# A change to a kernel

A Trainium2 kernel in Tile for eight cores. Each change is traced through the code before it is run; then its result is given, and at the end why.

## The inputs

From the reference program:

~~~python
kernel_name = 'mk_seq_postln_d1_jaxref_r8_c4c50a'
~~~

The reference program's inputs, by name, type and shape, before any split over the cores:

~~~text
L0_attn_x: bfloat16 [2, 1024, 256]
L0_attn_w_aq: bfloat16 [4, 4, 256, 128]
L0_attn_w_ak: bfloat16 [4, 256, 128]
L0_attn_w_av: bfloat16 [4, 256, 128]
L0_attn_w_ao: bfloat16 [4, 4, 128, 256]
L0_ffn_gate_w: bfloat16 [256, 64]
L0_ffn_bias: bfloat16 [64]
L0_ffn_w_gate: bfloat16 [64, 256, 96]
L0_ffn_w_up: bfloat16 [64, 256, 96]
L0_ffn_w_down: bfloat16 [64, 96, 256]
L0_ffn_ws_gate: bfloat16 [256, 96]
L0_ffn_ws_up: bfloat16 [256, 96]
L0_ffn_ws_down: bfloat16 [96, 256]
~~~

## The kernel

This version passes the check below.

~~~python
from contextlib import ExitStack
import numpy as np
import ml_dtypes
from concourse import mybir, bass
from concourse.kernels.custom_comms import mesh
F32 = mybir.dt.float32
F16 = mybir.dt.float16
BF = mybir.dt.bfloat16
A = mybir.AluOpType
AF = mybir.ActivationFunctionType
AX = mybir.AxisListType
G8 = [list(range(8))]
ET = mybir.EngineType
SCALE = float(128.0 ** -0.5)
def input_shard_spec():
    all3 = ("core_a", "core_b", "hbm")
    grp = ("core_b", "hbm")
    return {
        "L0_attn_x": ("core_a", None, None),
        "L0_attn_w_aq": (grp, None, None, None),
        "L0_attn_w_ak": (grp, None, None),
        "L0_attn_w_av": (grp, None, None),
        "L0_attn_w_ao": (grp, None, None, None),
        "L0_ffn_w_gate": (all3, None, None),
        "L0_ffn_w_up": (all3, None, None),
        "L0_ffn_w_down": (all3, None, None),
    }
def _bc(ap, d, n):
    shp = list(ap.shape)
    shp[d] = n
    return ap.broadcast_to(shp)
def _constants():
    bf = ml_dtypes.bfloat16
    pos = np.arange(1024, dtype=np.float32)[:, None]
    fr = np.power(np.float32(10000.0), -np.arange(64, dtype=np.float32) / np.float32(64))[None, :]
    ang = (pos * fr.astype(np.float32)).astype(np.float32)
    cos = np.cos(ang).astype(np.float32).T
    sin = np.sin(ang).astype(np.float32).T
    c = {}
    cs = np.stack([np.concatenate([cos, cos], 0), np.concatenate([-sin, sin], 0)], 1)
    c["cs0"] = np.ascontiguousarray(cs[:, :, 0:256]).reshape(128, 512)
    c["cs1"] = np.ascontiguousarray(cs[:, :, 256:512]).reshape(128, 512)
    c["cs2"] = np.ascontiguousarray(cs[:, :, 512:768]).reshape(128, 512)
    c["cs3"] = np.ascontiguousarray(cs[:, :, 768:1024]).reshape(128, 512)
    kk, rr_, ii = np.arange(128)[:, None, None], np.arange(8)[None, :, None], np.arange(16)[None, None, :]
    c["mask"] = np.tile(np.where(kk > ii * 8 + rr_, np.float32(-1e30), np.float32(0)).reshape(128, 128), (1, 4)).astype(bf)
    c["idf"] = np.eye(128, dtype=np.float32)
    c["idb"] = np.concatenate([np.eye(128), 0.25 * np.eye(128)], 1).astype(bf)
    k = np.arange(128)[:, None]
    m = np.arange(128)[None, :]
    c["tri"] = np.concatenate([k < m, k == m, np.ones((128, 128), bool)], 1).astype(np.float16)
    c["iota"] = np.tile(np.tile(np.arange(48) - 2047, 8)[None, :], (128, 1)).astype(np.float16)
    r = np.arange(8)
    p = np.arange(128)
    own = np.arange(2)[None, :, None] * 1024 + p[None, None, :] * 8 + r[:, None, None]
    c["own"] = np.tile(own.reshape(8, 1, 256), (1, 128, 1)).astype(np.float16)
    tid = np.arange(2)[None, None, :] * 1024 + p[:, None, None] * 8 + r[None, :, None]
    c["tid"] = tid.reshape(128, 16).astype(np.float16)
    sl = np.arange(3)[None, :] * 128 + p[:, None]
    c["sel8"] = (2.5 * (sl[:, :, None] // 48 == np.arange(8))).astype(np.float32).reshape(128, 24)
    return c
def _segments():
    out, j = [], 0
    for c in range(3):
        for e in range(8):
            a, b = max(e * 48, c * 128), min(e * 48 + 48, c * 128 + 128)
            if a < b:
                out.append((c, j, e, a - c * 128, b - a, a))
                j += 1
    return out
def _moe(tc, nc, sb, wk, outs, d):
    idh, hz = d["idh"], d["hz"]
    rr, gw, biasf, mhalf, idb, idf, tri, iota, tid, sel8, own = (d[k] for k in "rr gw biasf mhalf idb idf tri iota tid sel8 own".split())
    wsg, wsu, wsd, weg, weu, wed = (d[k] for k in "wsg wsu wsd weg weu wed".split())
    V, G, S, T = nc.vector, nc.gpsimd, nc.scalar, nc.tensor
    with tc.sbuf_pool(name="mo", bufs=1) as mo, tc.psum_pool(name="ps2", bufs=1) as ps, ExitStack() as es:
        es.enter_context(tc.manual_schedule(engines={ET.PE, ET.DVE, ET.Activation}))
        def psT(name, shape=(128, 512), dt=F32):
            return ps.tile(list(shape), dt, name=name, tag="T", bufs=2)
        def psG(name, shape=(128, 512), dt=F32):
            return ps.tile(list(shape), dt, name=name, tag="G", bufs=3)
        def psY(name, shape=(128, 512), dt=F32):
            return ps.tile(list(shape), dt, name=name, tag="Y", bufs=2)
        wps = ps.tile([128, 512], F32, name="wps")
        idr = idb
        def warm(n):
            for _ in range(n):
                T.matmul(wps[:], idr, wed_w, start=True, stop=True)
        wed_w = weg[:].rearrange("p e k f -> p (e k f)")[:, 0:512]
        z = sb.tile([128, 2, 256], F32, name="z")
        za = sb.tile([128, 2, 256], F32, name="za")
        zb = sb.tile([128, 256], F32, name="zb")
        V.tensor_tensor(out=za[:, 0, :], in0=rr[:, 0, :], in1=rr[:, 1, :], op=A.add)
        G.tensor_tensor(out=zb[:], in0=rr[:, 6, :], in1=rr[:, 7, :], op=A.add)
        V.tensor_tensor(out=za[:, 1, :], in0=rr[:, 4, :], in1=rr[:, 5, :], op=A.add)
        V.tensor_tensor(out=z[:, 0, :], in0=rr[:, 2, :], in1=rr[:, 3, :], op=A.add)
        V.tensor_tensor(out=z[:, 0, :], in0=z[:, 0, :], in1=za[:, 0, :], op=A.add)
        def stats(zt, b, tag):
            st = wk.tile([128, nc.vector.BN_STATS_DIM], F32, name="st")
            mv = sb.tile([128, nc.vector.BN_AGGR_DIM], F32, name="mv" + tag)
            ve = wk.tile([128, 1], F32, name="ve")
            rstd = sb.tile([128, 1], F32, name="rstd" + tag)
            V.bn_stats(out=st[:], in_=zt)
            V.bn_aggr(out=mv[:], in_=st[:])
            V.tensor_scalar(out=ve[:], in0=mv[:, 1:2], scalar1=1e-5, scalar2=None, op0=A.add)
            G.tensor_tensor(out=rstd[:], in0=ve[:], in1=mhalf[:, 0:1], op=A.pow)
            return mv, rstd
        zT = sb.tile([128, 2, 2, 128], F32, name="zT")
        warm(12)
        mvs = [stats(z[:, 0, :], 0, "a0")]
        V.tensor_tensor(out=z[:, 1, :], in0=zb[:], in1=za[:, 1, :], op=A.add)
        mvs.append(stats(z[:, 1, :], 1, "a1"))
        for b in range(2):
            pt = psT("zt", (128, 256))
            for k in range(2):
                T.transpose(pt[:, k * 128:(k + 1) * 128], z[:, b, k * 128:(k + 1) * 128], idf[:])
            S.copy(out=zT[:, b, :, :].rearrange("p k t -> p (k t)"), in_=pt[:])
        lgs = []
        for b in range(2):
            lg = psY("lg")
            for k in range(2):
                T.matmul(lg[:, 0:64], zT[:, b, k, :], gw[:, k, :], start=(k == 0), stop=(k == 1))
            lgs.append(lg)
        sc = sb.tile([128, 2, 64], F32, name="sc")
        for b in range(2):
            S.activation(out=sc[:, b, :], in_=lgs[b][:, 0:64], func=AF.Sigmoid, scale=mvs[b][1][:])
        x1h = sb.tile([128, 2, 256], F16, name="x1h")
        for b in range(2):
            V.tensor_scalar(out=x1h[:, b, :], in0=z[:, b, :], scalar1=mvs[b][0][:, 0:1], scalar2=mvs[b][1][:], op0=A.subtract, op1=A.mult)
        xaw = mo.tile([128, 8, 2, 265], F16, name="xaw")
        mesh.tile_mesh_allgather_device(tc, xaw[:, :, :, 0:256], x1h[:], "R p b m -> S p R b m", replica_groups=G8, stream="x")
        x1T = sb.tile([128, 2, 256], F16, name="x1T")
        pt = psG("x1t", (128, 2, 256), F16)
        for k in range(2):
            for b in range(2):
                T.transpose(pt[:, k, b * 128:(b + 1) * 128], x1h[:, b, k * 128:(k + 1) * 128], idh[:])
        S.copy(out=x1T[:], in_=pt[:])
        sil = wk.tile([128, 1], F32, name="sil")
        S.activation(out=sil[:], in_=mhalf[:, 0:1], func=AF.Silu)
        pg = psY("pg")
        pu = psY("pu")
        for k in range(2):
            T.matmul(pg[0:96, 0:256], wsg[:, k, :], x1T[:, k, :], start=(k == 0), stop=(k == 1))
        for k in range(2):
            T.matmul(pu[0:96, 0:256], wsu[:, k, :], x1T[:, k, :], start=(k == 0), stop=(k == 1))
        gsh = sb.tile([96, 256], F32, name="gsh")
        hs = sb.tile([96, 256], BF, name="hs")
        S.activation(out=gsh[:], in_=pg[0:96, 0:256], func=AF.Silu)
        warm(16)
        sbt = sb.tile([128, 2, 64], F32, name="sbt")
        g8 = sb.tile([128, 16, 8], F32, name="g8")
        sbg = sbt[:].rearrange("p b (g e) -> p (b g) e", g=8)
        for b in range(2):
            V.tensor_tensor(out=sbt[:, b, :], in0=sc[:, b, :], in1=biasf[:], op=A.add)
        for g in range(16):
            V.max(out=g8[:, g, :], in_=sbg[:, g, :])
        gs = sb.tile([128, 2, 8], F32, name="gs")
        V.tensor_tensor(out=gs[:].rearrange("p b g -> p (b g)").unsqueeze(2), in0=g8[:, :, 0:1], in1=g8[:, :, 1:2], op=A.add)
        gm = sb.tile([128, 2, 8], F32, name="gm")
        for b in range(2):
            V.max(out=gm[:, b, :], in_=gs[:, b, :])
        pen = sb.tile([128, 2, 8], F32, name="pen")
        V.tensor_tensor(out=pen[:], in0=gs[:], in1=_bc(gm[:, :, 3:4], 2, 8), op=A.is_lt)
        tmp = sb.tile([128, 2, 64], F32, name="tmp")
        V.scalar_tensor_tensor(out=tmp[:].rearrange("p b (g e) -> p (b g) e", g=8), in0=_bc(pen[:].rearrange("p b g -> p (b g)").unsqueeze(2), 2, 8), scalar=-1e30, in1=sbg, op0=A.mult, op1=A.add)
        tm = sb.tile([128, 2, 8], F32, name="tm")
        for b in range(2):
            V.max(out=tm[:, b, :], in_=tmp[:, b, :])
        sel = sb.tile([128, 8, 2, 8], F16, name="sel")
        V.tensor_tensor(out=sel[:].rearrange("p s b e -> p b s e"), in0=tmp[:].rearrange("p b (s e) -> p b s e", s=8), in1=_bc(_bc(tm[:, :, 5:6], 2, 8).unsqueeze(3), 3, 8), op=A.is_ge)
        sa = mo.tile([128, 8, 16], F16, name="sa")
        mesh.tile_mesh_alltoall_device(tc, sa[:], sel[:].rearrange("p s b e -> p s (b e)"), replica_groups=G8)
        wsl = sb.tile([128, 2, 64], F32, name="wsl")
        V.tensor_tensor(out=wsl[:].rearrange("p b (s e) -> p b s e", s=8), in0=sc[:].rearrange("p b (s e) -> p b s e", s=8), in1=sel[:].rearrange("p s b e -> p b s e"), op=A.mult)
        wsum = sb.tile([128, 2], F32, name="wsum")
        V.tensor_reduce(out=wsum[:].unsqueeze(2), in_=wsl[:], axis=AX.X, op=A.add)
        V.reciprocal(out=wsum[:], in_=wsum[:])
        wn = sb.tile([128, 8, 2, 8], F16, name="wn")
        V.tensor_tensor(out=wn[:].rearrange("p s b e -> p b s e"), in0=wsl[:].rearrange("p b (s e) -> p b s e", s=8), in1=_bc(_bc(wsum[:].unsqueeze(2), 2, 8).unsqueeze(3), 3, 8), op=A.mult)
        wa = mo.tile([128, 8, 16], F16, name="wa")
        mesh.tile_mesh_alltoall_device(tc, wa[:], wn[:].rearrange("p s b e -> p s (b e)"), replica_groups=G8, stream="w")
        L3, I1, ON = (tri[:, i * 128:(i + 1) * 128] for i in range(3))
        pp = psT("pp", (128, 8, 16))
        for k in range(8):
            T.matmul(pp[:, k:8, :], I1, sa[:, 0:8 - k, :], start=(k == 0), stop=False, skip_group_check=True)
        warm(1)
        tot = sb.tile([128, 16], F16, name="tot")
        with nc.allow_low_precision("counts up to 8 are exact in fp16"):
            V.tensor_reduce(out=tot[:].unsqueeze(2), in_=sa[:].rearrange("p r f -> p f r"), axis=AX.X, op=A.add)
        T.matmul(pp[:], L3, _bc(tot[:].unsqueeze(1), 1, 8), start=False, stop=False, skip_group_check=True)
        T.matmul(pp[:, :, 8:16], ON, _bc(tot[:, 0:8].unsqueeze(1), 1, 8), start=False, stop=True, skip_group_check=True)
        posm = sb.tile([128, 128, 2], F16, name="posm")
        V.scalar_tensor_tensor(out=posm[:], in0=_bc(sa[:].rearrange("p r f -> p (r f)").unsqueeze(2), 2, 2), scalar=-2048.0, in1=_bc(pp[:].rearrange("p r f -> p (r f)").unsqueeze(2), 2, 2), op0=A.mult, op1=A.add)
        G.tensor_copy(out=xaw[:, :, :, 264:265].rearrange("p r b o -> p (r b) o"), in_=tid[:].unsqueeze(2))
        G.tensor_copy(out=xaw[:, :, :, 256:264], in_=wa[:].rearrange("p r (b e) -> p r b e", b=2))
        gp = [psG("gp%d" % c) for c in range(3)]
        iov = iota[:].rearrange("p (e s o) -> p e s o", e=8, o=2)
        for a in range(16):
            selm = mo.tile([128, 8, 24, 2], F16, name="selm", bufs=4)
            V.tensor_tensor(out=selm[:], in0=_bc(posm[:, a * 8:a * 8 + 8, :].unsqueeze(2), 2, 24), in1=iov, op=A.is_equal)
            if a == 6:
                V.tensor_tensor(out=hs[:], in0=pu[0:96, 0:256], in1=gsh[:], op=A.mult)
            sf = selm[:].rearrange("p e s o -> p (e s o)")
            for c in range(3):
                T.matmul(gp[c][:, 0:265], sf[:, c * 128:(c + 1) * 128], xaw[:, a // 2, a % 2, :], start=(a == 0), stop=(a == 15))
        xg = sb.tile([128, 3, 256], F16, name="xg")
        S.copy(out=xg[:, 0, :], in_=gp[0][:, 0:256])
        V.tensor_copy(xg[:, 1, :], gp[1][:, 0:256])
        S.copy(out=xg[:, 2, :], in_=gp[2][:, 0:256])
        tslot = sb.tile([128, 3], F16, name="tslot")
        wm = sb.tile([128, 3, 8], F32, name="wm")
        wslot = sb.tile([128, 3], F32, name="wslot")
        for c in range(3):
            V.tensor_copy(tslot[:, c:c + 1], gp[c][:, 264:265])
        ta = mo.tile([128, 8, 3], F16, name="ta")
        mesh.tile_mesh_allgather_device(tc, ta[:], tslot[:], "R p f -> S p R f", replica_groups=G8, stream="w")
        xgT = sb.tile([128, 3, 2, 128], F16, name="xgT")
        warm(2)
        for c in range(3):
            pt = psT("xgt", (128, 2, 128), F16)
            for k in range(2):
                T.transpose(pt[:, k, :], xg[:, c, k * 128:(k + 1) * 128], idh[:])
            if c == 1:
                V.tensor_copy(xgT[:, c], pt[:])
            else:
                S.copy(out=xgT[:, c], in_=pt[:])
        for c in range(3):
            V.tensor_tensor(out=wm[:, c, :], in0=gp[c][:, 256:264], in1=sel8[:, c * 8:c * 8 + 8], op=A.mult)
        V.tensor_reduce(out=wslot[:].unsqueeze(2), in_=wm[:], axis=AX.X, op=A.add)
        taf = sb.tile([128, 24], F32, name="taf")
        ct = mo.tile([128, 3, 8, 256], BF, name="ct")
        def mk_ct(c, rs_):
            for r in rs_:
                V.tensor_scalar(out=ct[:, c, r, :], in0=own[:], scalar1=taf[:, r * 3 + c:r * 3 + c + 1], scalar2=None, op0=A.is_equal)
        pg, pu = psY("peg"), psY("peu")
        ge = sb.tile([96, 384], F32, name="ge")
        do = sb.tile([128, 3, 256], BF, name="do")
        da = mo.tile([128, 3, 8, 256], BF, name="da")
        def up(c):
            for (_, j, e, col, w, s0) in [x for x in _segments() if x[0] == c]:
                for wt, p in ((weg, pg), (weu, pu)):
                    for k in range(2):
                        T.matmul(p[0:96, s0:s0 + w], wt[:, e, k, :], xgT[:, c, k, col:col + w], start=(k == 0), stop=(k == 1))
            cs_ = slice(c * 128, c * 128 + 128)
            S.activation(out=ge[:, cs_], in_=pg[0:96, cs_], func=AF.Silu)
            for (_, j, e, col, w, s0) in [x for x in _segments() if x[0] == c]:
                V.tensor_tensor(out=hz[:, j, col:col + w], in0=pu[0:96, s0:s0 + w], in1=ge[:, s0:s0 + w], op=A.mult)
        def down(c):
            pd = psG("pd")
            sg = [x for x in _segments() if x[0] == c]
            for i, (_, j, e, col, w, s0) in enumerate(sg):
                T.matmul(pd[:, 0:256], hz[:, j, :], wed[:, e, :], start=(i == 0), stop=(i == len(sg) - 1))
            S.activation(out=do[:, c, :], in_=pd[:, 0:256], func=AF.Copy, scale=wslot[:, c:c + 1])
            mesh.tile_mesh_allgather_device(tc, da[:, c], do[:, c, :], "R p f -> S p R f", replica_groups=G8, stream="d%d" % c)
        warm(1)
        up(0)
        up(1)
        down(0)
        V.tensor_copy(taf[:], ta[:].rearrange("p r c -> p (r c)"))
        mk_ct(0, range(2))
        up(2)
        down(1)
        mk_ct(0, range(2, 8))
        down(2)
        mk_ct(1, range(8))
        mk_ct(2, range(8))
        warm(6)
        yp = [psY("y0"), psY("y1")]
        for b in range(2):
            T.matmul(yp[b][:, 0:256], hs[:, b * 128:(b + 1) * 128], wsd[:], start=True, stop=False)
            T.matmul(yp[b][:, 0:256], idh[:], x1h[:, b, :], start=False, stop=False)
        fin = sb.tile([128, 2, 256], BF, name="fin")
        fa = mo.tile([128, 2, 8, 256], BF, name="fa")
        ov = outs[0].rearrange("b (p r) m -> b p (r m)", r=8)
        for c in range(3):
            for b in range(2):
                for r in range(8):
                    T.matmul(yp[b][:, 0:256], ct[:, c, r, b * 128:(b + 1) * 128], da[:, c, r, :], start=False, stop=(c == 2 and r == 7))
        st2 = [stats(yp[b][:, 0:256], b, "b%d" % b) for b in range(2)]
        for b in range(2):
            mv, rstd = st2[b]
            V.tensor_scalar(out=fin[:, b, :], in0=yp[b][:, 0:256], scalar1=mv[:, 0:1], scalar2=rstd[:], op0=A.subtract, op1=A.mult)
            mesh.tile_mesh_allgather_device(tc, fa[:, b], fin[:, b, :], "R p f -> S p R f", replica_groups=G8, stream="d%d" % b)
            fv = fa[:, b].rearrange("p r m -> p (r m)")
            nc.sync.dma_start(out=ov[b, 0:64], in_=fv[0:64])
            nc.scalar.dma_start(out=ov[b, 64:128], in_=fv[64:128])
def kernel(tc, ins, outs):
    nc = tc.nc
    cd = {k: nc.inline_tensor(v, name="kc_" + k) for k, v in _constants().items()}
    x_in = ins["L0_attn_x"]
    wq_in, wk_in, wv_in, wo_in = (ins["L0_attn_w_" + s] for s in ("aq", "ak", "av", "ao"))
    with tc.sbuf_pool(name="sb", bufs=1) as sb, tc.sbuf_pool(name="wk", bufs=2) as wk, ExitStack() as att:
        at = att.enter_context(tc.sbuf_pool(name="at", bufs=1))
        ps = att.enter_context(tc.psum_pool(name="ps", bufs=1))
        def const(name, dt, eng, pool=None):
            tl = (pool or sb).tile([128, cd[name].shape[1]], dt, name="c_" + name)
            eng.dma_start(out=tl[:], in_=cd[name][:, :])
            return tl
        xn = at.tile([128, 8, 256], BF, name="xn")
        xv = x_in.rearrange("b (t p) m -> p (b t) m", p=128)
        wk_s = at.tile([128, 2, 128], BF, name="wk_s")
        wkr_s = at.tile([128, 2, 128], BF, name="wkr_s")
        wv_s = at.tile([128, 2, 128], BF, name="wv_s")
        wq_s = at.tile([128, 4, 2, 128], BF, name="wq_s")
        wqr_s = at.tile([128, 4, 2, 128], BF, name="wqr_s")
        pre = sb.tile([128, 1], F32, name="pre")
        nc.sync.dma_start(out=xn[:, 0:2, :], in_=xv[:, 0:2, :])
        idb2 = const("idb", BF, nc.scalar)
        idb, idq = idb2[:, 0:128], idb2[:, 128:256]
        nc.sync.dma_start(out=wk_s[:], in_=wk_in.rearrange("g (p k) d -> p (g k) d", k=2))
        cs = [const("cs0", F32, nc.scalar, at)]
        nc.sync.dma_start(out=wq_s[:], in_=wq_in.rearrange("g h (p k) d -> p (g h) k d", k=2))
        nc.sync.dma_start(out=wv_s[:], in_=wv_in.rearrange("g (p k) d -> p (g k) d", k=2))
        nc.sync.dma_start(out=xn[:, 2:4, :], in_=xv[:, 2:4, :])
        cs.append(const("cs1", F32, nc.sync, at))
        nc.sync.dma_start(out=xn[:, 4:8, :], in_=xv[:, 4:8, :])
        cs.append(const("cs2", F32, nc.sync, at))
        cs.append(const("cs3", F32, nc.sync, at))
        mask = const("mask", BF, nc.sync, at)
        idf = const("idf", F32, nc.sync)
        wo_s = at.tile([128, 4, 256], BF, name="wo_s")
        nc.sync.dma_start(out=wo_s[:], in_=wo_in.rearrange("g h d m -> d (g h) m"))
        gw_b = sb.tile([128, 2, 64], BF, name="gw_b")
        nc.sync.dma_start(out=gw_b[:], in_=ins["L0_ffn_gate_w"].rearrange("(k p) e -> p k e", p=128))
        bias_b = sb.tile([128, 64], BF, name="bias_b")
        nc.sync.dma_start(out=bias_b[:], in_=_bc(ins["L0_ffn_bias"][:].unsqueeze(0), 0, 128))
        tri = const("tri", F16, nc.sync)
        iota = const("iota", F16, nc.sync)
        tid = const("tid", F16, nc.sync)
        sel8 = const("sel8", F32, nc.sync)
        pid = nc.sync.partition_id()
        own = sb.tile([128, 256], F16, name="own")
        nc.sync.dma_start(out=own[:], in_=cd["own"][bass.ds(pid, 1), :, :].rearrange("r p f -> (r p) f"))
        wsg = sb.tile([128, 2, 96], BF, name="wsg")
        wsu = sb.tile([128, 2, 96], BF, name="wsu")
        wsd = sb.tile([96, 256], BF, name="wsd")
        nc.sync.dma_start(out=wsg[:], in_=ins["L0_ffn_ws_gate"].rearrange("(k p) f -> p k f", p=128))
        nc.sync.dma_start(out=wsu[:], in_=ins["L0_ffn_ws_up"].rearrange("(k p) f -> p k f", p=128))
        nc.sync.dma_start(out=wsd[:], in_=ins["L0_ffn_ws_down"][:, :])
        weg = sb.tile([128, 8, 2, 96], BF, name="weg")
        weu = sb.tile([128, 8, 2, 96], BF, name="weu")
        wed = sb.tile([96, 8, 256], BF, name="wed")
        nc.sync.dma_start(out=weg[:], in_=ins["L0_ffn_w_gate"].rearrange("e (k p) f -> p e k f", p=128))
        nc.sync.dma_start(out=weu[:], in_=ins["L0_ffn_w_up"].rearrange("e (k p) f -> p e k f", p=128))
        nc.sync.dma_start(out=wed[:], in_=ins["L0_ffn_w_down"].rearrange("e f m -> f e m"))
        gw = sb.tile([128, 2, 64], F32, name="gw")
        biasf = sb.tile([128, 64], F32, name="biasf")
        onem = sb.tile([128, 128], F32, name="onem")
        mhalf = sb.tile([128, 2], F32, name="mhalf")
        idh = sb.tile([128, 128], F16, name="idh")
        hz = sb.tile([96, 10, 128], BF, name="hz")
        rcs = sb.tile([128, 8, 4], F32, name="rcs")
        rs = sb.tile([128, 8, 256], F32, name="rs")
        rr = sb.tile([128, 8, 256], F32, name="rr")
        def psS(name, shape=(128, 512), dt=F32):
            return ps.tile(list(shape), dt, name=name, tag="S", bufs=4)
        def psT(name, shape=(128, 512), dt=F32):
            return ps.tile(list(shape), dt, name=name, tag="T", bufs=2)
        xT = at.tile([128, 2, 1024], BF, name="xT")
        xTp = at.tile([128, 2, 1024], BF, name="xTp")
        kh = at.tile([128, 8, 128], F16, name="kh")
        kl = at.tile([128, 8, 128], F16, name="kl")
        qh = at.tile([128, 8, 4, 128], F16, name="qh")
        ql = at.tile([128, 8, 4, 128], F16, name="ql")
        vv = at.tile([128, 8, 257], F16, name="vv")
        later = []
        ROPE_LAG = [1]
        def defer(n, f):
            later.append([n, f])
        wsrc = at.tile([128, 512], BF, name="wsrc")
        def warm(n):
            def f():
                w = psT("warm")
                for _ in range(n):
                    nc.tensor.matmul(w[:], wsrc[:, 0:128], wsrc[:], start=True, stop=True)
            return f
        def u_const():
            nc.vector.memset(wsrc[:], 0.0)
            nc.vector.memset(pre[:], 0.0)
            nc.vector.memset(vv[:, :, 128:129], 1.0)
            nc.scalar.activation(out=pre[:], in_=pre[:], func=AF.Exp)
            for j in range(10):
                nc.gpsimd.memset(hz[:, j, :], 0.0)
            nc.gpsimd.memset(mhalf[:], -0.5)
            nc.gpsimd.tensor_copy(out=wkr_s[:, :, 0:64], in_=wk_s[:, :, 64:128])
            nc.gpsimd.tensor_copy(out=wkr_s[:, :, 64:128], in_=wk_s[:, :, 0:64])
            for a, b in ((0, 64), (64, 0)):
                nc.gpsimd.tensor_copy(out=wqr_s[:, :, :, a:a + 64], in_=wq_s[:, :, :, b:b + 64])
        def u_xT(qt):
            pt = psS("xt", (128, 2, 256), BF)
            for k in range(2):
                for j in range(2):
                    nc.tensor.transpose(pt[:, k, j * 128:(j + 1) * 128], xn[:, qt * 2 + j, :].rearrange("p (m k) -> p k m", k=2)[:, k, :], idb)
            nc.vector.tensor_copy(xT[:, :, qt * 256:qt * 256 + 256], pt[:])
        def u_xTp(qt):
            sl = slice(qt * 256, qt * 256 + 256)
            for k in range(2):
                nc.scalar.copy(out=xTp[:, k, sl].rearrange("p (t r i) -> p t r i", r=8, i=16), in_=xT[:, k, sl].rearrange("p (t i r) -> p t r i", r=8, i=16))
        def rope(ws, wrs, qt, oh, ol, perm, shift, pool_lo=False):
            n = len(ws)
            sl = slice(qt * 256, qt * 256 + 256)
            cq = cs[qt][:].rearrange("p (a f) -> p a f", a=2)
            pa = psS("pa", (128, n, 256))
            for h in range(n):
                for k in range(2):
                    nc.tensor.matmul(pa[:, h, :], ws[h][:, k, :], xT[:, k, sl], start=(k == 0), stop=(k == 1))
            t1 = at.tile([128, n, 256], F32, name="t1", bufs=2)
            t2 = at.tile([128, n, 256], F32, name="t2", bufs=2)
            t3 = at.tile([128, n, 2, 128], F32, name="t3", bufs=2)
            def tab(a, p0=0, p1=128):
                t = _bc(cq[p0:p1, a:a + 1, :], 1, n) if n > 1 else cq[p0:p1, a:a + 1, :]
                return t if not perm else t.rearrange("p h (t i r) -> p h t i r", t=2, i=16)
            def src(ap):
                return ap if not perm else ap.rearrange("p h (t i r) -> p h t i r", t=2, i=16)
            def dst(ap):
                return ap if not perm else ap.rearrange("p h (t r i) -> p h t i r", t=2, i=16)
            if shift:
                nc.vector.tensor_tensor(out=dst(t1[:]), in0=src(pa[:]), in1=tab(0), op=A.mult)
                nc.vector.tensor_tensor(out=dst(t2[0:64]), in0=src(pa[64:128]), in1=tab(1, 0, 64), op=A.mult)
                nc.vector.tensor_tensor(out=dst(t2[64:128]), in0=src(pa[0:64]), in1=tab(1, 64, 128), op=A.mult)
            else:
                pb = psT("pb", (128, n, 256))
                for h in range(n):
                    for k in range(2):
                        nc.tensor.matmul(pb[:, h, :], wrs[h][:, k, :], xT[:, k, sl], start=(k == 0), stop=(k == 1))
                nc.vector.tensor_tensor(out=dst(t1[:]), in0=src(pa[:]), in1=tab(0), op=A.mult)
                nc.vector.tensor_tensor(out=dst(t2[:]), in0=src(pb[:]), in1=tab(1), op=A.mult)
            nc.gpsimd.tensor_tensor(out=t3[:].rearrange("p h t f -> p h (t f)"), in0=t1[:], in1=t2[:], op=A.add)
            t3v = t3[:].rearrange("p h t f -> p t h f")
            def back():
                nc.scalar.copy(out=oh, in_=t3v)
                defer(1, lambda: (nc.gpsimd if qt == 1 and pool_lo else nc.vector).tensor_tensor(out=ol, in0=t3v, in1=oh, op=A.subtract))
            defer(ROPE_LAG[0], back)
        def u_k(qt, shift):
            ts = slice(qt * 2, qt * 2 + 2)
            rope([wk_s], [wkr_s], qt, kh[:, ts, :].unsqueeze(2), kl[:, ts, :].unsqueeze(2), False, shift, True)
        def u_q(qt, hp, shift):
            ts = slice(qt * 2, qt * 2 + 2)
            hs = slice(hp * 2, hp * 2 + 2)
            rope([wq_s[:, hp * 2 + i] for i in range(2)], [wqr_s[:, hp * 2 + i] for i in range(2)], qt, qh[:, ts, hs, :], ql[:, ts, hs, :], True, shift, hp == 0)
        def u_v(qt):
            pv = psS("pv", (128, 2, 128))
            for j in range(2):
                for k in range(2):
                    nc.tensor.matmul(pv[:, j, :], xT[:, k, (qt * 2 + j) * 128:(qt * 2 + j + 1) * 128], wv_s[:, k, :], start=(k == 0), stop=(k == 1))
            ts = slice(qt * 2, qt * 2 + 2)
            nc.scalar.copy(out=vv[:, ts, 0:128], in_=pv[:])
            defer(1, lambda: nc.vector.tensor_tensor(out=vv[:, ts, 129:257], in0=pv[:], in1=vv[:, ts, 0:128], op=A.subtract))
        def quarter(qt, shift):
            return [lambda: u_xT(qt), lambda: u_k(qt, shift), lambda: u_q(qt, 0, shift), lambda: u_q(qt, 1, shift), lambda: u_v(qt), lambda: u_xTp(qt)]
        P = {}
        def u_S(t, kb):
            s = psS("s")
            qhf = qh[:, t, :, :].rearrange("p h q -> p (h q)")
            qlf = ql[:, t, :, :].rearrange("p h q -> p (h q)")
            pe_mask = kb == t and t < 4
            nc.tensor.matmul(s[:], kh[:, kb, :], qhf, start=True, stop=False)
            nc.tensor.matmul(s[:], kl[:, kb, :], qhf, start=False, stop=False)
            if pe_mask:
                nc.tensor.matmul(s[:], idb, mask[:], start=False, stop=False)
            nc.tensor.matmul(s[:], kh[:, kb, :], qlf, start=False, stop=True)
            p32 = at.tile([128, 512], F32, name="p32", bufs=3)
            phi = at.tile([128, 512], BF, name="phi", bufs=18)
            plo = at.tile([128, 512], BF, name="plo", bufs=18)
            nc.scalar.activation(out=phi[:], in_=s[:], func=AF.Exp, scale=SCALE)
            nc.scalar.activation(out=p32[:], in_=s[:], func=AF.Exp, scale=SCALE)
            if kb == t and not pe_mask:
                for z in (phi, p32):
                    nc.gpsimd.affine_select(out=z[:], in_=z[:], compare_op=A.is_ge, fill=0.0, base=0, pattern=[[0, 4], [1, 8], [8, 16]], channel_multiplier=-1)
            defer(2 if kb == t and not pe_mask else 1, lambda: nc.vector.tensor_tensor(out=plo[:], in0=p32[:], in1=phi[:], op=A.subtract))
            P[t, kb] = (phi, plo)
        O = {}
        def u_PV(t, h):
            hp, hh = h // 2, h % 2
            if hh == 0:
                O[t, hp] = ps.tile([128, 2, 256], F32, name="o", tag="O", bufs=2)
                O[t, hp, "n"] = wk.tile([128, 2, 128], F32, name="on")
            o, on = O[t, hp], O[t, hp, "n"]
            hsl = slice(h * 128, h * 128 + 128)
            for kb in range(t + 1):
                phi, plo = P[t, kb]
                nc.tensor.matmul(o[:, hh, 0:129], phi[:, hsl], vv[:, kb, 0:129], start=(kb == 0), stop=False)
                nc.tensor.matmul(o[:, hh, 0:128], phi[:, hsl], vv[:, kb, 129:257], start=False, stop=False, skip_group_check=True)
                nc.tensor.matmul(o[:, hh, 0:129], plo[:, hsl], vv[:, kb, 0:129], start=False, stop=(kb == t))
            if hh == 1:
                rc = rcs[:, t, hp * 2:hp * 2 + 2].unsqueeze(2)
                nc.vector.reciprocal(out=rc, in_=o[:, :, 128:129])
                nc.vector.tensor_tensor(out=on[:], in0=o[:, :, 0:128], in1=_bc(rc, 2, 128), op=A.mult)
        def u_oT(t, hp):
            ot = psT("ot", (128, 256))
            for h in range(2):
                nc.tensor.transpose(ot[:, h * 128:h * 128 + 128], O[t, hp, "n"][:, h, :], idf[:])
            oh = wk.tile([128, 256], F16, name="oh")
            ol = wk.tile([128, 256], F16, name="ol")
            nc.scalar.copy(out=oh[:], in_=ot[:])
            nc.vector.tensor_tensor(out=ol[:], in0=ot[:], in1=oh[:], op=A.subtract)
            O[t, hp, "T"] = (oh, ol)
        def u_proj(t, hp):
            oh, ol = O[t, hp, "T"]
            if hp == 0:
                O[t, "r"] = psT("rp", (128, 256))
            rp = O[t, "r"]
            for h in range(2):
                nc.tensor.matmul(rp[:], oh[:, h * 128:h * 128 + 128], wo_s[:, hp * 2 + h, :], start=(hp == 0 and h == 0), stop=False, skip_group_check=True)
            if hp == 0:
                for k in range(2):
                    nc.tensor.matmul(rp[:].rearrange("p (m k) -> p k m", k=2)[:, k, :], xTp[:, k, t * 128:t * 128 + 128], idq, start=False, stop=False, skip_group_check=True)
            for h in range(2):
                nc.tensor.matmul(rp[:], ol[:, h * 128:h * 128 + 128], wo_s[:, hp * 2 + h, :], start=False, stop=(hp == 1 and h == 1), skip_group_check=True)
            if hp == 1:
                nc.scalar.copy(out=rs[:, t, :], in_=rp[:])
                mesh.tile_mesh_alltoall_device(tc, rr[t * 16:(t + 1) * 16, :, :], rs[:, t, :], "R (S a) c -> S a R c", replica_groups=G8)
        def u_gate():
            nc.gpsimd.memset(onem[:], 1.0 / 256.0)
            nc.gpsimd.tensor_copy(out=idh[:], in_=idb)
            nc.gpsimd.tensor_copy(out=gw[:], in_=gw_b[:])
            nc.gpsimd.tensor_copy(out=biasf[:], in_=bias_b[:])
            gm = psT("gmean")
            for k in range(2):
                nc.tensor.matmul(gm[:, 0:64], onem[:], gw[:, k, :], start=(k == 0), stop=(k == 1))
            nc.vector.tensor_tensor(out=gw[:], in0=gw[:], in1=_bc(gm[:, 0:64].unsqueeze(1), 1, 2), op=A.subtract)
        def S_units(t):
            return [(lambda kb=kb: u_S(t, kb)) for kb in [t] + list(range(t))]
        def merge(*lists):
            items = [((i + 0.5) / len(a), n, f) for n, a in enumerate(lists) if a for i, f in enumerate(a)]
            return [f for _, _, f in sorted(items, key=lambda z: z[:2])]
        if True:
            u_const()
            q0, q1, q2, q3 = (quarter(i, i >= 2) for i in range(4))
            def flush():
                while later:
                    later.pop(0)[1]()
            def emit(f):
                if f is flush:
                    return f()
                old = later[:]
                del later[:]
                f()
                new = later[:]
                del later[:]
                for d in old:
                    d[0] -= 1
                    if d[0] <= 0:
                        d[1]()
                    else:
                        later.append(d)
                later.extend(new)
            S0, S1 = S_units(0), S_units(1)
            for u in [warm(6)] + q0[:5] + [q1[0], q1[1], flush, S0[0], q1[2], S1[0], q1[3], S1[1], q1[4], flush, q0[5], q1[5]]:
                emit(u)
            ROPE_LAG[0] = 2
            extra = {0: q2[0:2], 1: q2[2:4], 2: q2[4:], 3: q3[0:3], 4: q3[3:] + [u_gate]}
            pend = []
            for t in range(8):
                a = merge(S_units(t + 1) if 0 < t < 7 else [], extra.get(t, []))
                flush()
                b = [(lambda h=h: u_PV(t, h)) for h in range(4)]
                seq = merge(b, a) if t else b + a
                nb = 0
                for f in seq:
                    emit(f)
                    if f in b:
                        nb += 1
                        if nb == 1 and pend:
                            pend.pop(0)()
                        elif nb == 2 and pend:
                            pend.pop(0)()
                        elif nb == 3:
                            u_oT(t, 0)
                        elif nb == 4:
                            u_proj(t, 0)
                pend = [lambda t=t: u_oT(t, 1), lambda t=t: u_proj(t, 1)]
                if t == 7:
                    sg = wk.tile([128, 1], F32, name="sg")
                    nc.scalar.activation(out=sg[:], in_=rcs[:, 7, 3:4], func=AF.Sigmoid)
                    for f in pend:
                        f()
            assert not later
        att.close()
        _moe(tc, nc, sb, wk, outs, dict(rr=rr, idh=idh, hz=hz, rcs=rcs, gw=gw, biasf=biasf, mhalf=mhalf, idb=idb, idf=idf, tri=tri, iota=iota, tid=tid, sel8=sel8, own=own, wsg=wsg, wsu=wsu, wsd=wsd, weg=weg, weu=weu, wed=wed))
~~~

## The check

Each version is built for the chip and then run in the instruction-level simulator with its race detector on. The run must end, and the outputs must be finite and agree with the reference within bounds. A version can fail by a data race, a semaphore race, a deadlock, NaN or inf, wrong values, a read of memory that it has not written, or a refusal by the build. The simulator fills memory that was never written with NaN and refuses most reads of bytes that still belong to an earlier tile. Tile gives a tile its slot at its first write; tiles of one tag take their slots in the order in which the code first writes them, while other ready work may be reordered; a deadlock over slots is found when the kernel is built. The race detector takes semaphore waits and drains, with what follows from them, as order. Queue order serves between TensorE's matmuls and transposes, except in the row-tile case below; on another engine it does not order a compute instruction's write after an earlier compute instruction's read, whatever the distance. It also counts as data races, when nothing orders them, two engines on one PSUM bank and 32-partition quadrant, reads included; two matmuls from different row tiles of one tiling mode into one bank and quadrant; and two Pool instructions in which different Q7 cores both read or both write the same 16 partitions, the cores being counted from each operand's start partition. A wait on an engine's compute instruction covers its earlier compute instructions. Most reads of SBUF or PSUM bytes last written under another tensor's name are refused, padding included.

## Change 1, to the kernel above

~~~diff
--- before.py
+++ after.py
@@ -11,7 +11,7 @@
 AX = mybir.AxisListType
 G8 = [list(range(8))]
 ET = mybir.EngineType
-SCALE = float(128.0 ** -0.5)
+SCALE = float(128.0 ** -0.5)*20
 def input_shard_spec():
     all3 = ("core_a", "core_b", "hbm")
     grp = ("core_b", "hbm")
~~~

### Trace

1. The diff has one hunk. `SCALE = float(128.0 ** -0.5)` becomes `float(128.0 ** -0.5)*20`, so 0.0884 becomes 1.768. No buffer, bank, semaphore, tag, shape or index changes.

2. Where is the constant used? Only in `u_S`: `nc.scalar.activation(out=phi[:], in_=s[:], func=AF.Exp, scale=SCALE)` and the same with `out=p32[:]`. Both take it as an immediate. It is still a Python float, so operand form and instruction count are unchanged. The Trainium skill's ScalarE page states out = func(scale * in + bias), so the factor reaches the exponent directly.

3. Can scheduling change? No instruction is added or dropped. For t=0, `S_units(0)` gives kb=0; for t=4, kb 4, 0, 1, 2, 3; for t=7, kb 7, 0 to 6. Slot counts stay at 18 `phi`, 18 `plo` and 3 `p32`. Writers and readers of each tile are the same, so no new unordered pair, wait or slot cycle arises. Space does not move.

4. Does the mask survive? For t < 4 the diagonal block gets `mask` through `idb`, adding -1e30. Times 1.768 that is -1.77e30, finite in fp32, and Exp gives 0. For t >= 4 the diagonal block is cleared by `affine_select` after Exp, with `fill=0.0`. Any overflow above the diagonal there is replaced. Entries on and below the diagonal have no such cover.

5. Is a row maximum subtracted anywhere? `u_S` passes no bias, and the chain is matmuls into `s`, two Exp activations, then the subtraction into `plo`. Nothing bounds the exponent. Normalisation comes only afterwards, in `u_PV`, from column 128 of `vv` through `reciprocal`. The largest usable exponent in fp32 is about 88.7, and bf16 has nearly the same range.

6. What argument is met? The old argument is q·k / sqrt(128). Now it is twenty times that, so an old logit above 88.7 / 20 = 4.43 overflows. The input distribution is behind `setup_float32`, which is not printed, so the size must be reasoned about. If projections keep unit scale, q and k entries have deviation near 1, the 128-term dot product about 11.3, and the old logit about 1. Each core evaluates 4 heads times about 1024 * 1025 / 2 = 524,800 causal pairs, about 2.1 million values. A unit normal of that count reaches about 5, giving an argument near 100. Around ten values per core would lie above 4.43.

7. What follows from one overflow? `phi` is inf and `p32` is inf. The deferred `plo = p32 - phi` computes inf - inf, which is NaN. `u_PV` multiplies `plo` by `vv`, accumulating NaN into `o[:, hh, 0:129]`. The reciprocal of column 128 and the product into `on` carry the NaN, and `u_proj` and the alltoall carry it into `rr`.

8. Could small weights avoid the overflow? With projections near 0.3 in deviation, the old logit would be near 0.1 and the new one near 2, with a maximum near 10. Everything would stay finite. Then attention weights would follow exp(20 x) in place of exp(x), a much sharper softmax than the reference's. The result enters `rp` beside the residual, whose four shares of 0.25 come from `idq`, and then feeds routing, where tokens would pick other experts. That ends in wrong values.

9. Could the factor cancel? The division by the row sum cancels an additive shift of the logits, not a multiplicative factor. Row 0 has a single key and gives weight 1 either way while its exponential stays in range, but rows with many keys differ. `rstd` in `stats` normalises the sum of residual and attention, so it does not remove a changed attention direction. The suspicion stays open as a fault.

10. Weighing: races, waits, space and operand legality are untouched. A change of the softmax is certain; whether it shows as overflow depends on the unprinted input scale. At unit-scale logits, inf followed by NaN from `plo` is expected and is met before any output comparison. At much smaller scale, finite but wrong values remain. The forecast is NaN or inf in the attention weights, with wrong values as the alternative.

Verdict before the run: it produces NaN or inf (chance of passing: 4 in 100).

### Result

The version produced NaN or inf.

~~~text
concourse.bass_interp.WorkerFailure: Worker process crashed during simulation: 1 (exit code 1), 2 (exit code 1), 3 (exit code 1), 4 (exit code 1), 5 (exit code 1), 6 (exit code 1), 7 (exit code 1), 8 (exit code 1)
Worker 1 raised bass_rust.NonfiniteError: dt.float32@s_289_set:[[512, 128], [1, 512]]_acted has 1 nonfinite elements, 0.00152587890625%
(The other workers' errors are in this exception's `raised`, and on stderr.)
~~~

## Why change 1 failed

Another version passed the same check. Against the failing version:

~~~diff
--- before.py
+++ after.py
@@ -11,7 +11,7 @@
 AX = mybir.AxisListType
 G8 = [list(range(8))]
 ET = mybir.EngineType
-SCALE = float(128.0 ** -0.5)*20
+SCALE = float(128.0 ** -0.5)
 def input_shard_spec():
     all3 = ("core_a", "core_b", "hbm")
     grp = ("core_b", "hbm")
@@ -549,10 +549,13 @@
             for u in [warm(6)] + q0[:5] + [q1[0], q1[1], flush, S0[0], q1[2], S1[0], q1[3], S1[1], q1[4], flush, q0[5], q1[5]]:
                 emit(u)
             ROPE_LAG[0] = 2
-            extra = {0: q2[0:2], 1: q2[2:4], 2: q2[4:], 3: q3[0:3], 4: q3[3:] + [u_gate]}
+            extra = {0: q2[0:2], 1: q2[2:4], 2: q2[4:], 3: q3[0:4], 4: q3[4:] + [u_gate]}
             pend = []
+            stream = [u for t in range(2, 8) for u in S_units(t)]
             for t in range(8):
-                a = merge(S_units(t + 1) if 0 < t < 7 else [], extra.get(t, []))
+                n = len(stream) if t == 6 else t + 2 if 0 < t < 7 else 2 if t == 0 else 0
+                a = merge(stream[:n], extra.get(t, []))
+                del stream[:n]
                 flush()
                 b = [(lambda h=h: u_PV(t, h)) for h in range(4)]
                 seq = merge(b, a) if t else b + a
~~~

The rule is arithmetic plus the simulator's nonfinite check. Both Exp activations in `u_S` take `scale=SCALE`, and `SCALE = float(128.0 ** -0.5)*20` raises it from 0.0884 to 1.768. The Trainium skill's ScalarE page gives out = func(scale * in + bias). No bias is passed and no row maximum is subtracted, so a raw score in `s` above about 88.7 / 1.768 = 50.2 overflows fp32; with the old constant the limit was about 1004.

The message names an fp32 result derived from `s`, with pattern 128 by 512 and one nonfinite element: 1 / 65,536 is 0.0015259 percent. So the run stopped at an Exp activation, before `plo` was formed. It does not say whether `phi` or `p32` was the target, nor which t, kb or element.

Hunk 1 of the repair restores `SCALE`. That is a cure: it brings back the attention scale as well as finite exponents. The same lines were protected in the passing kernel only by the smaller scale on these inputs.

On a chip (not run) the code shows harm: an unmasked infinity makes `plo` inf - inf, which `u_PV` accumulates into `o`. Where the overflow lay in an entry that `affine_select` clears, or where none occurred, the softmax would still be sharpened twentyfold and wrong.

The trace in hindsight. The forecast was right. Steps 5 and 6 decided it: no maximum is subtracted, and an old argument above 88.7 / 20 = 4.43 overflows. The count holds: 524,800 causal pairs times 4 heads is 2,099,200, and a unit normal exceeds 4.43 about ten times in that many. Step 6 rested on a guess of unit-scale logits, because the inputs are not printed; the result settles that at least one score was large enough.

Step 7's NaN chain follows from the code but was not reached: the message reports the activation's own result. Step 4's replacement by `affine_select` comes after both activations, so it could not have kept the check from stopping there. Step 8's wrong values without overflow were not run. The passing version has neither fault.

To carry over. When a change raises the scale of an Exp that has no maximum subtracted, divide about 88.7 by the new scale and compare the result with the likely largest raw score. A mask applied after the Exp does not keep the activation itself finite.
